# A change to a kernel

A Trainium2 kernel in Tile for eight cores. Each change is traced through the code before it is run; then its result is given, and at the end why.

## The inputs

The reference program's inputs, by name, type and shape, before any split over the cores:

~~~text
x: bfloat16 [128, 128, 512]
adj: bfloat16 [128, 128, 128]
L0_gnn_W: bfloat16 [8, 512, 64]
L0_gnn_b: bfloat16 [8, 64]
L0_gnn_a_self: bfloat16 [8, 64]
L0_gnn_a_neigh: bfloat16 [8, 64]
L1_gnn_W1: bfloat16 [1024, 512]
L1_gnn_b1: bfloat16 [1024]
L1_gnn_gamma: bfloat16 [1024]
L1_gnn_beta: bfloat16 [1024]
L1_gnn_W2: bfloat16 [512, 1024]
L1_gnn_b2: bfloat16 [512]
~~~

## The kernel

This version passes the check below.

~~~python
from concourse import mybir
import concourse.bass as bass
from concourse.libnrt import PhysicalAddress, get_dma_mask_from_physical, logical_to_physical_core_id
BF = mybir.dt.bfloat16
F32 = mybir.dt.float32
A = mybir.AluOpType
ACT = mybir.ActivationFunctionType
ET = mybir.EngineType
NB = 16
G = 2
NG = NB // G
SAFE = 50.0
RG = [list(range(8))]
def input_shard_spec():
    ax = ("core_a", "core_b", "hbm")
    return {"x": (ax, None, None), "adj": (ax, None, None)}
def kernel(tc, ins, outs):
    nc = tc.nc
    x, adj = ins["x"], ins["adj"]
    W, b0 = ins["L0_gnn_W"], ins["L0_gnn_b"]
    a_s, a_n = ins["L0_gnn_a_self"], ins["L0_gnn_a_neigh"]
    W1, b1 = ins["L1_gnn_W1"], ins["L1_gnn_b1"]
    gam, bet = ins["L1_gnn_gamma"], ins["L1_gnn_beta"]
    W2, b2 = ins["L1_gnn_W2"], ins["L1_gnn_b2"]
    out = outs[0]
    V, S, P_, T, SP = nc.vector, nc.scalar, nc.gpsimd, nc.tensor, nc.sync
    def bc(ap, shape):
        return ap.to_broadcast(shape)
    with (
        tc.tile_pool(name="const", bufs=1) as cp,
        tc.tile_pool(name="work", bufs=2) as wp,
        tc.tile_pool(name="ppz", bufs=2, space=bass.MemoryType.PSUM) as ppz,
        tc.tile_pool(name="pmm", bufs=2, space=bass.MemoryType.PSUM) as pmm,
        tc.tile_pool(name="slow", bufs=1) as sp,
        tc.tile_pool(name="pacc", bufs=1, space=bass.MemoryType.PSUM) as pacc,
        tc.tile_pool(name="php", bufs=2, space=bass.MemoryType.PSUM) as php,
        tc.tile_pool(name="dram", bufs=1, space=bass.MemoryType.DRAM) as dp,
    ):
        every = {ET.PE, ET.SP, ET.DVE, ET.Activation, ET.Pool}
        order = tc.manual_schedule(engines=every)
        order.__enter__()
        wz = cp.tile([128, 256], BF, name="wz")
        def keep_warm(n):
            pt = pacc.tile([128, 2, 512], F32, name="acc")
            for _ in range(n):
                T.matmul(pt[:, 0, 0:256], lhsT=wz[:, 0:128], rhs=wz[:], start=True, stop=True)
        ident = cp.tile([128, 128], BF, name="ident")
        identf = cp.tile([128, 128], F32, name="identf")
        V.memset(identf[:], 0.0)
        V.memset(wz[:], 0.5)
        keep_warm(9)
        P_.affine_select(out=identf[:], in_=identf[:], compare_op=A.not_equal, fill=1.0, base=0,
                         pattern=[[-1, 128]], channel_multiplier=1)
        V.tensor_copy(out=ident[:], in_=identf[:])
        ones1 = cp.tile([128, 1], BF, name="ones1")
        V.memset(ones1[:], 1.0)
        epsc = cp.tile([128, 1], F32, name="epsc")
        V.memset(epsc[:], 1e-5)
        mhalf = cp.tile([128, 1], F32, name="mhalf")
        V.memset(mhalf[:], -0.5)
        warm = cp.tile([128, 1], F32, name="warm")
        S.activation(out=warm[:], in_=epsc[:], func=ACT.Exp)
        Ab = cp.tile([128, 8, 2, 2], BF, name="Ab")
        V.memset(Ab[:], 0.0)
        w1 = cp.tile([128, NB, 2], BF, name="w1")
        V.memset(w1[:], 1.0)
        hTs = []
        for i in range(2):
            h_ = cp.tile([128, 8, G, 130], BF, name=f"hT{i}")
            V.memset(h_[:, :, :, 128:130], 1.0)
            hTs.append(h_)
        xs = [cp.tile([128, G, 512], BF, name=f"x{g}") for g in range(NG)]
        Wsb = cp.tile([128, 8, 4, 64], BF, name="Wsb")
        W1n = cp.tile([128, 8, 512], BF, name="W1n")
        W2n = cp.tile([128, 4, 1024], BF, name="W2n")
        b0B = cp.tile([128, 512], BF, name="b0B")
        b2B = cp.tile([128, 512], BF, name="b2B")
        An = cp.tile([128, NB, 128], BF, name="An")
        avec = cp.tile([16, 2, 64], BF, name="avec")
        cvec = cp.tile([24, 128], BF, name="cvec")
        wrow = cp.tile([NB, 128], BF, name="wrow")
        xv = x.rearrange("(g n) c d -> g c n d", n=G)
        adv = adj.rearrange("n c e -> c n e")
        W1v = W1.rearrange("(a p) d -> p a d", p=128)
        SP.dma_start(xs[0][:], xv[0])
        SP.dma_start(avec[0:8, :, :], bc(a_s[:, :].unsqueeze(1), [8, 2, 64]))
        SP.dma_start(avec[8:16, :, :], bc(a_n[:, :].unsqueeze(1), [8, 2, 64]))
        P_.dma_start(wrow[:], adj[:, 0, :])
        P_.dma_start(cvec[0:8, :], b1.rearrange("(k p) -> k p", p=128))
        P_.dma_start(cvec[8:16, :], gam.rearrange("(k p) -> k p", p=128))
        P_.dma_start(cvec[16:24, :], bet.rearrange("(k p) -> k p", p=128))
        SP.dma_start(Wsb[:].rearrange("p h k u -> p h (k u)"), W.rearrange("h (p k) u -> p h (k u)", k=4))
        SP.dma_start(An[:, 0:4, :], adv[:, 0:4, :])
        SP.dma_start(b0B[:], b0.rearrange("h u -> (h u)").partition_broadcast(128))
        SP.dma_start(xs[1][:], xv[1])
        SP.dma_start(W1n[:, 0:4, :], W1v[:, 0:4, :])
        SP.dma_start(W1n[:, 4:8, :], W1v[:, 4:8, :])
        SP.dma_start(xs[2][:], xv[2])
        SP.dma_start(xs[3][:], xv[3])
        SP.dma_start(W2n[:], W2.rearrange("(a p) h -> p a h", p=128))
        SP.dma_start(xs[4][:], xv[4])
        gsc = cp.tile([128, 8, 2], BF, name="gsc")
        rows = cp.tile([2, 512], BF, name="rows")
        sel = cp.tile([2, 2, 128], BF, name="sel")
        V.tensor_copy(out=sel[:], in_=bc(ident[0:2, 0:2].unsqueeze(2), [2, 2, 128]))
        xTs = [cp.tile([128, 4, G, 128], BF, name=f"xT{g}") for g in range(NG)]
        def xpose(g, act=False):
            for n in range(G):
                pt = ppz.tile([128, 4, 128], BF, name="pz") if n else pmm.tile([128, 4, 128], BF, name="mm")
                xk = xs[g][:, n, :].rearrange("p (f k) -> p k f", k=4)
                for k in range(4):
                    T.transpose(pt[:, k, :], xk[:, k, :], ident[:])
                if n == 0 or act:
                    S.copy(out=xTs[g][:, :, n, :], in_=pt[:])
                else:
                    V.tensor_copy(out=xTs[g][:, :, n, :], in_=pt[:])
        Wa = cp.tile([128, 4, 16], BF, name="Wa")
        WT = cp.tile([128, 4, 4, 128], BF, name="WT")
        ccol = cp.tile([128, 24], F32, name="ccol")
        def wa_part():
            pa_ = php.tile([128, 16], BF, name="hp")
            T.transpose(pa_[:], avec[:].rearrange("p a u -> p (a u)"), ident[0:16, 0:16])
            for k2 in range(2):
                rows = slice(64 * k2, 64 * k2 + 64)
                V.tensor_copy(out=Ab[rows, :, k2, :], in_=pa_[rows, :].rearrange("p (t h) -> p h t", t=2))
            for c in range(4):
                pt = ppz.tile([128, 4, 128], BF, name="pz") if c > 1 else pmm.tile([128, 4, 128], BF, name="mm")
                for m in range(4):
                    h, kp = 2 * c + m // 2, m % 2
                    T.transpose(pt[:, m, :], Wsb[:, h, 2 * kp:2 * kp + 2, :].rearrange("p k u -> p (k u)"), ident[:])
                if c % 2:
                    S.copy(out=WT[:, c], in_=pt[:])
                else:
                    V.tensor_copy(out=WT[:, c], in_=pt[:])
        def wa_sum():
            pw = php.tile([128, 8, 2, 4], F32, name="hp")
            for h in range(8):
                for kp in range(2):
                    T.matmul(pw[:, h, kp, :], lhsT=WT[:, h // 2, 2 * (h % 2) + kp, :],
                             rhs=Ab[:, h].rearrange("p k t -> p (k t)"), start=True, stop=True)
            for t in range(2):
                V.tensor_copy(out=Wa[:, :, 8 * t:8 * t + 8],
                              in_=pw[:].rearrange("p h kp (k t) -> p (kp k) h t", t=2)[:, :, :, t])
        sc = cp.tile([128, NB, 16], F32, name="sc")
        E8 = cp.tile([128, NB, 8, 2], BF, name="E8")
        E2 = cp.tile([128, NB, 8], BF, name="E2")
        Fb = [cp.tile([128, 4, 8, 128], BF, name=f"F{q}") for q in range(4)]
        def scores(b0_, nb):
            ps = php.tile([128, nb, 16], F32, name="hp")
            for j in range(nb):
                g, n = (b0_ + j) // G, (b0_ + j) % G
                for k in range(4):
                    T.matmul(ps[:, j, :], lhsT=xTs[g][:, k, n, :], rhs=Wa[:, k, :], start=k == 0, stop=k == 3)
            scs = cp.tile([128, nb, 8], F32, name=f"scs{b0_}")
            V.tensor_copy(out=scs[:], in_=ps[:, :, 0:8])
            V.tensor_copy(out=sc[:, b0_:b0_ + nb, :], in_=ps[:])
            return scs
        def factors(b0_, nb, scs):
            ns = slice(b0_, b0_ + nb)
            pst = php.tile([8 * nb, 128], F32, name="hp")
            T.transpose(pst[:], scs[:].rearrange("p a b -> p (a b)"), identf[:])
            Fr = cp.tile([8 * nb, 128], BF, name=f"Fr{b0_}")
            S.activation(out=Fr[:], in_=pst[:], func=ACT.Exp, scale=-0.8)
            S.activation(out=E8[:, ns], in_=bc(sc[:, ns, 8:16].unsqueeze(3), [128, nb, 8, 2]), func=ACT.Exp, scale=0.8)
            S.activation(out=E2[:, ns, :], in_=sc[:, ns, 8:16], func=ACT.Exp, scale=0.2)
            return Fr
        fds = {}
        def rows_out(b0_, nb, Fr):
            fds[b0_] = fd = dp.tile([8 * nb, 128], BF, name=f"fd{b0_}")
            SP.dma_start(fd[:], Fr[:])
        def rows_in(b0_, nb):
            fd = fds[b0_]
            for a in range(0, nb, 2):
                j = (b0_ + a) % 4
                SP.dma_start(Fb[b0_ // 4][:, j:j + 2].rearrange("p a h i -> p (a h i)"),
                             fd[8 * a:8 * a + 16, :].rearrange("a i -> (a i)").partition_broadcast(128))
        def rows_dma(b0_, nb, Fr):
            rows_out(b0_, nb, Fr)
            rows_in(b0_, nb)
        def rows_pe(b0_, Fr):
            for a in range(2):
                for hh in range(2):
                    pf = ppz.tile([128, 4, 128], F32, name="pz") if a else pmm.tile([128, 4, 128], F32, name="mm")
                    for m in range(4):
                        r = 8 * a + 4 * hh + m
                        T.matmul(pf[:, m, :], lhsT=bc(ident[0:16, r:r + 1], [16, 128]), rhs=Fr[:], start=True, stop=True)
                    (S.copy if hh else V.tensor_copy)(out=Fb[b0_ // 4][:, (b0_ + a) % 4, 4 * hh:4 * hh + 4, :], in_=pf[:])
        def flag_a(b0_, nb):
            mx = cp.tile([128, 1], F32, name=f"mx{b0_}")
            V.tensor_reduce(out=mx[:], in_=sc[:, b0_:b0_ + nb, :], axis=mybir.AxisListType.XY, op=A.max,
                            apply_absolute_value=True)
            return mx
        def flag_b(b0_, mx):
            pm = php.tile([1, 128], F32, name="hp")
            T.transpose(pm[:], mx[:], identf[:])
            mr = cp.tile([1, 1], F32, name=f"mr{b0_}")
            V.tensor_reduce(out=mr[:], in_=pm[:], axis=mybir.AxisListType.X, op=A.max)
            fl = cp.tile([1, 1], mybir.dt.int32, name=f"fl{b0_}")
            V.tensor_scalar(out=fl[:], in0=mr[:], scalar1=SAFE, scalar2=None, op0=A.is_le)
            return fl
        H = cp.tile([128, NB, 128], BF, name="H")
        HT = cp.tile([128, NB, 128], BF, name="HT")
        GT = cp.tile([128, NB, 128], BF, name="GT")
        Be = cp.tile([128, NB], F32, name="Be")
        G1 = cp.tile([128, NB], F32, name="G1")
        def guarded_recip(dst, src):
            msk = wp.tile([128, 4, 2], F32, name="msk")
            V.tensor_scalar(out=msk[:], in0=src, scalar1=0.0, scalar2=None, op0=A.is_gt)
            V.tensor_scalar(out=dst, in0=src, scalar1=1e-30, scalar2=None, op0=A.max)
            V.reciprocal(out=dst, in_=dst)
            V.tensor_tensor(out=dst, in0=dst, in1=msk[:], op=A.mult)
        def edge_w():
            pc = php.tile([128, NB], BF, name="hp")
            T.transpose(pc[:], wrow[:], ident[0:NB, 0:NB])
            V.tensor_copy(out=w1[:, :, 0], in_=pc[:])
        def small_cols():
            pc = php.tile([128, 24], BF, name="hp")
            T.transpose(pc[:], cvec[:], ident[0:24, 0:24])
            V.tensor_copy(out=ccol[:], in_=pc[:])
            V.tensor_scalar(out=gsc[:, :, 0], in0=ccol[:, 16:24], scalar1=0.5, scalar2=None, op0=A.mult)
            V.tensor_scalar(out=gsc[:, :, 1], in0=ccol[:, 8:16], scalar1=-1.0 / 1024, scalar2=None, op0=A.mult)
        def adj_h(q):
            ns = slice(4 * q, 4 * q + 4)
            V.tensor_scalar(out=H[:, ns, :], in0=An[:, ns, :], scalar1=0.0, scalar2=None, op0=A.not_equal)
        def adj_ht(q):
            ns = slice(4 * q, 4 * q + 4)
            p1 = pmm.tile([128, 4, 128], F32, name="mm")
            for j in range(4):
                T.matmul(p1[:, j, :], lhsT=H[:, 4 * q + j, :], rhs=ident[:], start=True, stop=True)
            S.copy(out=HT[:, ns, :], in_=p1[:])
        dgs, Us = {}, {}
        def adj_deg(q):
            ns = slice(4 * q, 4 * q + 4)
            pd = php.tile([128, 4, 4], F32, name="hp")
            for j in range(4):
                T.matmul(pd[:, j, 2:3], lhsT=H[:, 4 * q + j, :], rhs=ones1[:], start=True, stop=True)
                T.matmul(pd[:, j, 0:2], lhsT=HT[:, 4 * q + j, :], rhs=w1[:, 4 * q + j, :], start=True, stop=True)
            dd = wp.tile([128, 4, 2], F32, name="dd")
            guarded_recip(dd[:], pd[:, :, 0:3:2])
            V.tensor_copy(out=Be[:, ns], in_=dd[:, :, 1])
            V.tensor_tensor(out=G1[:, ns], in0=dd[:, :, 0], in1=pd[:, :, 1], op=A.mult)
            dg = wp.tile([128, 4, 128], BF, name="dg", bufs=2)
            for j in range(4):
                V.tensor_scalar(out=dg[:, j, :], in0=ident[:], scalar1=dd[:, j, 0:1], scalar2=None, op0=A.mult)
            dgs[q] = dg
        def adj_u_pe(q):
            dg = dgs.pop(q)
            Us[q] = p2 = ppz.tile([128, 4, 128], F32, name="pz")
            for j in range(4):
                T.matmul(p2[:, j, :], lhsT=H[:, 4 * q + j, :], rhs=dg[:, j, :], start=True, stop=True)
        def adj_u_out(q):
            ns = slice(4 * q, 4 * q + 4)
            p2 = Us.pop(q)
            U = wp.tile([128, 4, 128], BF, name="U", bufs=2)
            V.tensor_tensor(out=U[:], in0=p2[:], in1=bc(Be[:, ns].unsqueeze(2), [128, 4, 128]), op=A.mult)
            Us[q] = U
        def adj_u(q):
            adj_u_pe(q)
            adj_u_out(q)
        def adj_g(q):
            ns = slice(4 * q, 4 * q + 4)
            U = Us.pop(q)
            p3 = ppz.tile([128, 4, 128], F32, name="pz")
            for j in range(4):
                T.matmul(p3[:, j, :], lhsT=HT[:, 4 * q + j, :], rhs=U[:, j, :], start=True, stop=True)
            S.copy(out=GT[:, ns, :], in_=p3[:])
        W1T = cp.tile([128, 4, 1024], BF, name="W1T")
        W2T = cp.tile([128, 8, 512], BF, name="W2T")
        vB = cp.tile([128, 2, 512], BF, name="vB")
        def w1_t(hb):
            pt = php.tile([128, 4, 128], BF, name="hp") if hb % 2 else ppz.tile([128, 4, 128], BF, name="pz")
            for k in range(4):
                T.transpose(pt[:, k, :], W1n[:, hb, k * 128:(k + 1) * 128], ident[:])
            S.copy(out=W1T[:, :, hb * 128:(hb + 1) * 128], in_=pt[:])
        def w2_t(hb):
            pt = php.tile([128, 4, 128], BF, name="hp") if hb % 2 else ppz.tile([128, 4, 128], BF, name="pz")
            for o4 in range(4):
                T.transpose(pt[:, o4, :], W2n[:, o4, hb * 128:(hb + 1) * 128], ident[:])
            V.tensor_copy(out=W2T[:, hb, :], in_=pt[:].rearrange("p a b -> p (a b)"))
        def w1s(*hbs):
            for hb in hbs:
                w1_t(hb)
        def w2s(*hbs):
            for hb in hbs:
                w2_t(hb)
        def w2_rows():
            pr = php.tile([2, 512], F32, name="hp")
            for hb in range(8):
                T.matmul(pr[:], lhsT=gsc[:, hb, :], rhs=W2T[:, hb, :], start=hb == 0, stop=hb == 7)
            S.copy(out=rows[:], in_=pr[:])
        def w2_spread(t):
            pv = php.tile([128, 512], F32, name="hp")
            T.matmul(pv[:], lhsT=sel[:, t, :], rhs=rows[:], start=True, stop=True)
            S.copy(out=vB[:, t, :], in_=pv[:])
        def w2_centre(*hbs):
            for hb in hbs:
                if hb > 4:
                    S.activation(out=W2T[:, hb, :], in_=W2T[:, hb, :], func=ACT.Identity, scale=ccol[:, 8 + hb:9 + hb])
                    P_.tensor_tensor(out=W2T[:, hb, :], in0=W2T[:, hb, :], in1=vB[:, 1, :], op=A.add)
                else:
                    V.scalar_tensor_tensor(out=W2T[:, hb, :], in0=W2T[:, hb, :], scalar=ccol[:, 8 + hb:9 + hb],
                                           in1=vB[:, 1, :], op0=A.mult, op1=A.add)
        sT = dp.tile([NB, 16, 128], F32, name="sT")
        mT = dp.tile([NB, 8, 128], F32, name="mT")
        def guard(fl, b0_, nb, last):
            rv = nc.values_load(fl[0:1, 0:1], engines=[ET.DVE, ET.Activation, ET.SP], min_val=0, max_val=1)
            with tc.If(rv < 1):
                for b in range(b0_, b0_ + nb):
                    SP.dma_start(sT[b].rearrange("k j -> j k"), sc[:, b, :])
                    nBt = sp.tile([128, 8, 128], F32, name="sl0")
                    SP.dma_start(nBt[:].rearrange("p h j -> p (h j)"),
                                 sT[b, 8:16].rearrange("h j -> (h j)").partition_broadcast(128))
                    big = sp.tile([128, 128], F32, name="big")
                    V.tensor_scalar(out=big[:], in0=An[:, b, :], scalar1=0.0, scalar2=-1e30, op0=A.is_equal, op1=A.mult)
                    V.tensor_tensor(out=nBt[:], in0=nBt[:], in1=bc(big[:].unsqueeze(1), [128, 8, 128]), op=A.add)
                    m8 = sp.tile([128, 8], F32, name="m8")
                    V.tensor_reduce(out=m8[:], in_=nBt[:], axis=mybir.AxisListType.X, op=A.max)
                    V.tensor_tensor(out=m8[:], in0=m8[:], in1=sc[:, b, 0:8], op=A.add)
                    V.scalar_tensor_tensor(out=m8[:], in0=m8[:], scalar=0.2, in1=m8[:], op0=A.mult, op1=A.max)
                    SP.dma_start(mT[b].rearrange("h i -> i h"), m8[:])
                    sB = sp.tile([128, 8, 128], F32, name="sl0")
                    SP.dma_start(sB[:].rearrange("p h i -> p (h i)"),
                                 sT[b, 0:8].rearrange("h i -> (h i)").partition_broadcast(128))
                    mB = sp.tile([128, 8, 128], F32, name="sl1")
                    SP.dma_start(mB[:].rearrange("p h i -> p (h i)"), mT[b].rearrange("h i -> (h i)").partition_broadcast(128))
                    V.tensor_tensor(out=sB[:], in0=sB[:], in1=bc(sc[:, b, 8:16].unsqueeze(2), [128, 8, 128]), op=A.add)
                    V.scalar_tensor_tensor(out=sB[:], in0=sB[:], scalar=0.2, in1=sB[:], op0=A.mult, op1=A.max)
                    V.tensor_tensor(out=sB[:], in0=sB[:], in1=mB[:], op=A.subtract)
                    V.tensor_scalar(out=sB[:], in0=sB[:], scalar1=0.0, scalar2=None, op0=A.min)
                    S.activation(out=Fb[b // 4][:, b % 4], in_=sB[:], func=ACT.Exp)
                V.memset(E8[:, b0_:b0_ + nb], 0.0)
                V.memset(E2[:, b0_:b0_ + nb], 1.0)
                if last:
                    S.activation(out=warm[:], in_=epsc[:], func=ACT.Sqrt)
        stages = [dp.tile([8, 128 * 512], BF, name=f"stage{b}") for b in range(NB)]
        D = {}
        def tl(key, b, shape, dt=BF, bufs=2):
            D[key, b] = wp.tile(shape, dt, name=key, bufs=bufs)
            return D[key, b]
        def feats(b):
            g, n = b // G, b % G
            D["pf", b] = pf = pmm.tile([128, 512], F32, name="mm")
            for k in range(4):
                T.matmul(pf[:], lhsT=xTs[g][:, k, n, :], rhs=Wsb[:, :, k, :], start=k == 0, stop=k == 3)
            fr = tl("fr", b, [128, 8, 64])
            S.copy(out=fr[:], in_=pf[:].rearrange("p (h u) -> p h u", u=64))
        def bias(b):
            fb = tl("fb", b, [128, 512])
            P_.tensor_tensor(out=fb[:], in0=D["fr", b][:].rearrange("p h u -> p (h u)"), in1=b0B[:], op=A.add)
        def fe(b):
            if ("fb", b) not in D:
                bias(b)
            fb = D["fb", b]
            fe = tl("fe", b, [128, 8, 66], bufs=3)
            P_.tensor_copy(out=fe[:, :, 64], in_=E2[:, b, :])
            P_.tensor_tensor(out=fe[:, :, 0:64], in0=fb[:].rearrange("p (h u) -> p h u", u=64),
                             in1=bc(E2[:, b, :].unsqueeze(2), [128, 8, 64]), op=A.mult)
        def probs(b):
            Pm = tl("Pm", b, [128, 8, 128])
            V.tensor_tensor(out=Pm[:].rearrange("p h (i t) -> p h i t", t=2),
                            in0=Fb[b // 4][:, b % 4].rearrange("p h (i t) -> p h i t", t=2),
                            in1=bc(E8[:, b].unsqueeze(2), [128, 8, 64, 2]), op=A.max)
        def mask_probs(b):
            Pm = D["Pm", b]
            Pq = tl("Pq", b, [128, 8, 128])
            V.tensor_tensor(out=Pq[:], in0=Pm[:], in1=bc(HT[:, b, :].unsqueeze(1), [128, 8, 128]), op=A.mult)
        def attend(b):
            fe, Pq = D["fe", b], D["Pq", b]
            D["acc", b] = acc = pacc.tile([128, 2, 512], F32, name="acc")
            for h in range(8):
                T.matmul(acc[:, h // 4, (h % 4) * 65:(h % 4) * 65 + 65], lhsT=Pq[:, h, :], rhs=fe[:, h, 0:65], start=True, stop=True)
        def stats(key, b, z):
            V.bn_stats(out=tl(key + "s", b, [128, 6], F32)[:], in_=z)
        def aggr(key, b):
            V.bn_aggr(out=tl(key + "m", b, [128, 2], F32)[:], in_=D[key + "s", b][:])
        def root(key, b, var):
            r = tl(key + "r", b, [128, 1], F32)
            if key == "a" and b < 4:
                P_.tensor_scalar(out=r[:], in0=var, scalar1=1e-5, scalar2=None, op0=A.add)
                P_.tensor_tensor(out=r[:], in0=r[:], in1=mhalf[:], op=A.pow)
            else:
                S.activation(out=r[:], in_=var, func=ACT.Sqrt, bias=epsc[:])
        def rstd(key, b):
            r = D[key + "r", b]
            if key == "a" and b < 4:
                return r[:]
            V.reciprocal(out=r[:], in_=r[:])
            return r[:]
        def acc_out(b):
            rl = tl("rl", b, [128, 2, 256])
            S.activation(out=rl[:].rearrange("p a (h u) -> p a h u", u=64),
                         in_=D["acc", b][:, :, 0:260].rearrange("p a (h u) -> p a h u", u=65)[:, :, :, 0:64], func=ACT.Relu)
        def ln1_r(b):
            r = tl("r", b, [128, 2, 4, 2])
            with nc.allow_low_precision(reason="one rounding of the softmax scale, as fine as the bf16 rows it scales"):
                V.reciprocal(out=r[:], in_=bc(D["acc", b][:, :, 64:260:65].unsqueeze(3), [128, 2, 4, 2]))
        def ln1_t(b):
            V.tensor_tensor(out=tl("t", b, [128, 512])[:].rearrange("p (h i t) -> p h i t", h=8, t=2),
                            in0=D["rl", b][:].rearrange("p a (h i t) -> p (a h) i t", h=4, t=2),
                            in1=bc(D["r", b][:].rearrange("p a h t -> p (a h) t").unsqueeze(2), [128, 8, 32, 2]), op=A.mult)
        def ln1_z(b):
            V.tensor_tensor(out=tl("z1", b, [128, 512])[:], in0=D["t", b][:], in1=xs[b // G][:, b % G, :], op=A.add)
        def ln1_s(b):
            stats("a", b, D["z1", b][:])
        def ln1_g(b):
            aggr("a", b)
        def ln1_b(b):
            root("a", b, D["am", b][:, 1:2])
        def ln1_c(b):
            V.tensor_scalar(out=tl("y", b, [128, 512], bufs=5)[:], in0=D["z1", b][:], scalar1=D["am", b][:, 0:1],
                            scalar2=rstd("a", b), op0=A.subtract, op1=A.mult)
        def resid(b):
            rn, rn2 = tl("rn", b, [128, 512]), tl("rn2", b, [128, 512])
            S.activation(out=rn[:], in_=vB[:, 0, :], func=ACT.Identity, scale=G1[:, b:b + 1])
            P_.tensor_tensor(out=rn2[:], in0=rn[:], in1=b2B[:], op=A.add)
            P_.tensor_tensor(out=tl("yb", b, [128, 512], bufs=3)[:], in0=D["y", b][:], in1=rn2[:], op=A.add)
        def spread(b):
            g, n = b // G, b % G
            if n == 0:
                tl("GyT", g, [128, 4, G, 128])
            D["pg", b] = pg = php.tile([128, 4, 128], F32, name="hp")
            for k in range(4):
                T.matmul(pg[:, k, :], lhsT=D["y", b][:, k * 128:(k + 1) * 128], rhs=GT[:, b, :], start=True, stop=True)
        def spread_out(b):
            S.copy(out=D["GyT", b // G][:, :, b % G, :], in_=D["pg", b][:])
        def hidden(g, *hbs):
            hT, gy = hTs[g % 2], D["GyT", g]
            for hb in hbs:
                ph = php.tile([128, G * 128], F32, name="hp")
                for k in range(4):
                    T.matmul(ph[:], lhsT=W1T[:, k, hb * 128:(hb + 1) * 128], rhs=gy[:, k].rearrange("p n c -> p (n c)"),
                             start=k == 0, stop=k == 3)
                S.activation(out=hT[:, hb, :, 0:128], in_=ph[:].rearrange("p (n c) -> p n c", c=128), func=ACT.Relu,
                             bias=ccol[:, hb:hb + 1])
        def second_a(b):
            hT, n = hTs[b // G % 2], b % G
            D["pz", b] = pz = ppz.tile([128, 512], F32, name="pz")
            D["gr", b] = gr = php.tile([128, 129], F32, name="hp")
            for hb in range(4):
                T.matmul(pz[:], lhsT=hT[:, hb, n, 0:128], rhs=W2T[:, hb, :], start=hb == 0, stop=False)
            for hb in range(8):
                T.matmul(gr[:], lhsT=hT[:, hb, n, 0:128], rhs=hT[:, hb, n, 0:129], start=hb == 0, stop=hb == 7)
        def second_b(b):
            hT, n = hTs[b // G % 2], b % G
            for hb in range(4, 8):
                T.matmul(D["pz", b][:], lhsT=hT[:, hb, n, 0:128], rhs=W2T[:, hb, :], start=False, stop=hb == 7)
        def inner_s(b):
            tl("ss", b, [128, 4], F32)
            V.scalar_tensor_tensor(out=tl("junk", b, [128, 128])[:], in0=D["gr", b][:, 0:128], scalar=1.0 / 1024, in1=ident[:],
                                   op0=A.mult, op1=A.mult, accum_out=D["ss", b][:, 0:1])
            V.tensor_scalar(out=D["ss", b][:, 1:2], in0=D["gr", b][:, 128:129], scalar1=1.0 / 1024, scalar2=None, op0=A.mult)
        def inner_v(b):
            ss = D["ss", b]
            V.scalar_tensor_tensor(out=ss[:, 2:3], in0=ss[:, 1:2], scalar=ss[:, 1:2], in1=ss[:, 0:1], op0=A.mult, op1=A.subtract)
        def inner_m(b):
            ss = D["ss", b]
            V.tensor_scalar(out=ss[:, 2:3], in0=ss[:, 2:3], scalar1=-1.0, scalar2=0.0, op0=A.mult, op1=A.max)
        def inner_b(b):
            root("h", b, D["ss", b][:, 2:3])
        def inner_c(b):
            rstd("h", b)
        def scale_z(b):
            S.activation(out=tl("z", b, [128, 512])[:], in_=D["pz", b][:], func=ACT.Identity, scale=D["hr", b][:])
        def finish(b):
            D["pq", b] = pq = pmm.tile([128, 512], F32, name="mm")
            T.matmul(pq[:], lhsT=GT[:, b, :], rhs=D["z", b][:], start=True, stop=True)
        def ln2_q(b):
            q = tl("q", b, [128, 512])
            V.scalar_tensor_tensor(out=q[:], in0=D["yb", b][:], scalar=2.0, in1=D["pq", b][:], op0=A.mult, op1=A.add)
        def ln2_s(b):
            stats("q", b, D["q", b][:])
        def ln2_g(b):
            aggr("q", b)
        def ln2_b(b):
            root("q", b, D["qm", b][:, 1:2])
        def ln2_c(b):
            g, n = b // G, b % G
            if n == 0:
                tl("ot", g, [128, G, 512], bufs=3)
            V.tensor_scalar(out=D["ot", g][:, n, :], in0=D["q", b][:], scalar1=D["qm", b][:, 0:1], scalar2=rstd("q", b),
                            op0=A.subtract, op1=A.mult)
        ob = out.rearrange("(r b) c d -> r b c d", b=NB)
        def send(b):
            o = D["ot", b // G][:, b % G, :]
            for arm in tc.SwitchCoreId([ET.Pool, ET.SP], n=128):
                me = arm.logical % 8
                root = logical_to_physical_core_id(arm.logical - me, arm.node_id_4, trn_type="TRN2")
                if me == 0:
                    if b == 0:
                        cc.wait_entry_barrier(synchronizes=[s[:] for s in stages])
                    SP.dma_start(ob[0, b], o)
                    inc = 0
                    for r in range(1, 8):
                        src = logical_to_physical_core_id(arm.logical + r, arm.node_id_4, trn_type="TRN2")
                        inc += bin(get_dma_mask_from_physical(src, root)).count("1")
                    cc.wait_inc(cc.sems[b], inc, acquire=[stages[b][:]])
                    SP.dma_start(ob[1:8, b].rearrange("r c d -> r (c d)"), stages[b][1:8])
                else:
                    pa = PhysicalAddress.from_phys(root, node_id=arm.node_id_4)
                    cc.remote_dma(stages[b][me].rearrange("(c d) -> c d", c=128), o,
                                  remote_sem=cc.sems[b], pid=pa.pnc, routing_id=pa.rid,
                                  dma_engine_mask=get_dma_mask_from_physical(arm.pa.phys, root))
        def do(*steps):
            for f, b in steps:
                if 0 <= b < NB:
                    f(b)
        def hid(g, *hbs):
            if 0 <= g < NG:
                hidden(g, *hbs)
        def half_b2():
            V.tensor_scalar(out=b2B[:], in0=b2B[:], scalar1=0.5, scalar2=None, op0=A.mult)
        late = {}
        def flag2():
            late["mx"] = flag_a(4, 12)
        fill = {
            (0, 4): lambda: (adj_deg(1),),
            (0, 5): lambda: (adj_u(1), adj_h(2)),
            (1, 0): lambda: adj_g(1),
            (1, 2): lambda: adj_ht(2),
            (1, 5): lambda: adj_deg(2),
            (2, 1): lambda: (adj_u(2), adj_h(3)),
            (2, 3): lambda: adj_g(2),
            (3, 2): lambda: adj_ht(3),
            (3, 5): lambda: adj_deg(3),
            (4, 1): lambda: adj_u(3),
            (4, 3): lambda: adj_g(3),
        }
        def before():
            xpose(0)
            keep_warm(4)
            wa_part()
            edge_w()
            adj_h(0)
            adj_ht(0)
            wa_sum()
            adj_deg(0)
            do((feats, 0), (bias, 0))
            s0 = scores(0, 2)
            xpose(1)
            F0 = factors(0, 2, s0)
            s2 = scores(2, 2)
            mx = flag_a(0, 4)
            keep_warm(3)
            rows_pe(0, F0)
            fl = flag_b(0, mx)
            late["F2"] = factors(2, 2, s2)
            adj_u_pe(0)
            return fl
        def start():
            do((probs, 0), (mask_probs, 0), (fe, 0))
            adj_u_out(0)
            w1s(0)
            do((feats, 1), (bias, 1), (fe, 1))
            rows_out(2, 2, late["F2"])
            SP.dma_start(xs[5][:], xv[5])
            SP.dma_start(xs[6][:], xv[6])
            rows_in(2, 2)
            SP.dma_start(xs[7][:], xv[7])
            SP.dma_start(An[:, 4:16, :], adv[:, 4:16, :])
            SP.dma_start(b2B[:], b2[:].partition_broadcast(128))
            w1s(1)
            keep_warm(4)
            do((attend, 0), (acc_out, 0), (ln1_r, 0), (probs, 1), (mask_probs, 1))
            w1s(2, 3)
            adj_g(0)
            do((ln1_t, 0), (ln1_z, 0), (ln1_s, 0), (ln1_g, 0), (ln1_b, 0))
            w1s(4)
            do((attend, 1), (acc_out, 1), (ln1_r, 1))
            w1s(5)
            do((ln1_t, 1), (ln1_z, 1), (ln1_c, 0), (ln1_s, 1), (ln1_g, 1), (ln1_b, 1))
            w1s(6, 7)
            small_cols()
            xpose(2, True)
            keep_warm(8)
            do((spread, 0), (spread_out, 0), (feats, 2), (fe, 2))
            w2s(0, 1)
            keep_warm(4)
            do((ln1_c, 1), (spread, 1), (spread_out, 1), (probs, 2), (mask_probs, 2))
        def first():
            w2s(2, 3)
            hid(0, 0, 1)
            xpose(3, True)
            hid(0, 2, 3)
            do((attend, 2), (acc_out, 2), (probs, 3), (mask_probs, 3), (ln1_r, 2), (feats, 3), (fe, 3))
            w2s(4, 5)
            hid(0, 4, 5)
            w2s(6, 7)
            do((ln1_t, 2), (ln1_z, 2), (ln1_s, 2), (ln1_g, 2), (ln1_b, 2))
            hid(0, 6, 7)
            w2_rows()
            s4 = scores(4, 4)
            do((attend, 3), (acc_out, 3), (ln1_r, 3), (ln1_c, 2))
            w2_spread(1)
            xpose(4, True)
            w2_centre(0, 5, 1)
            do((ln1_t, 3), (ln1_z, 3), (ln1_s, 3), (ln1_g, 3), (ln1_b, 3))
            rows_dma(4, 4, factors(4, 4, s4))
            w2_centre(6, 2, 3)
            xpose(5, True)
            do((second_a, 0))
            s8 = scores(8, 4)
            xpose(6, True)
            w2_centre(7, 4)
            do((inner_s, 0), (inner_v, 0), (inner_m, 0), (ln1_c, 3))
            rows_dma(8, 4, factors(8, 4, s8))
            xpose(7)
            do((second_b, 0))
            s12 = scores(12, 4)
            mx = flag_a(4, 12)
            rows_dma(12, 4, factors(12, 4, s12))
            late["fl"] = flag_b(4, mx)
            do((inner_b, 0))
            w2_spread(0)
            half_b2()
            adj_h(1)
            adj_ht(1)
            do((resid, 0))
        def group(g):
            def slot(i):
                fill.get((g, i), lambda: None)()
            a, b = g * G, g * G + 1
            a1, b1, a2, b2, a0, b0_ = a + 2, b + 2, a + 4, b + 4, a - 2, b - 2
            last = g >= NG - 1
            if g:
                do((fe, b1))
            slot(0)
            hid(g, 0, 1)
            slot(6)
            do((attend, a1), (acc_out, a1), (ln1_r, a1))
            if g < NG:
                do((ln2_b, a0), (ln2_c, a0), (send, a0))
            do((ln1_t, a1), (ln1_z, a1))
            slot(1)
            hid(g, 2, 3)
            do((finish, b0_), (ln2_q, b0_), (ln1_s, a1), (ln2_s, b0_), (ln1_g, a1), (ln2_g, b0_))
            hid(g, 4, 5)
            if last:
                do((ln2_b, b0_), (ln2_c, b0_), (send, b0_))
            slot(2)
            do((attend, b1), (acc_out, b1))
            hid(g, 6, 7)
            do((ln1_b, a1), (ln1_r, b1), (ln1_c, a1), (ln1_t, b1), (ln1_z, b1))
            if not last:
                do((ln2_b, b0_))
            do((resid, a))
            slot(3)
            do((second_a, a), (inner_s, a), (ln1_s, b1), (inner_v, a), (ln1_g, b1))
            if not last:
                do((ln2_c, b0_), (send, b0_))
            do((inner_m, a), (ln1_b, b1), (inner_b, a), (second_b, a))
        def group_b(g):
            def slot(i):
                fill.get((g, i), lambda: None)()
            a, b = g * G, g * G + 1
            a1, b1, a2, b2, a0, b0_ = a + 2, b + 2, a + 4, b + 4, a - 2, b - 2
            last = g >= NG - 1
            slot(4)
            do((spread, a1), (spread_out, a1), (feats, a2), (probs, a2), (ln1_c, b1), (inner_c, a), (scale_z, a))
            do((fe, a2), (mask_probs, a2))
            do((second_a, b), (inner_s, b))
            if last:
                do((inner_v, b), (inner_m, b), (inner_b, b), (finish, a), (ln2_q, a), (ln2_s, a), (second_b, b), (resid, b), (inner_c, b), (scale_z, b),
                   (ln2_g, a), (ln2_b, a), (ln2_c, a), (send, a))
                return
            do((spread, b1), (spread_out, b1), (inner_v, b), (resid, b), (second_b, b), (inner_m, b),
               (inner_b, b), (probs, b2), (inner_c, b), (mask_probs, b2), (scale_z, b))
            slot(5)
            do((finish, a), (ln2_q, a), (ln2_s, a), (ln2_g, a), (feats, b2))
        fl0 = before()
        order.__exit__(None, None, None)
        guard(fl0, 0, 4, False)
        with tc.manual_schedule(engines=every):
            start()
            first()
        guard(late["fl"], 4, 12, True)
        with tc.collective(replica_groups=RG, shared_outs=[s[:] for s in stages], sems=NB) as cc:
            with tc.manual_schedule(engines=every):
                group_b(0)
                for g in range(1, NG + 1):
                    group(g)
                    group_b(g)
~~~

## The check

Each version is built for the chip and then run in the instruction-level simulator with its race detector on. The run must end, and the outputs must be finite and agree with the reference within bounds. A version can fail by a data race, a semaphore race, a deadlock, NaN or inf, wrong values, a read of memory that it has not written, or a refusal by the build. The simulator fills memory that was never written with NaN and refuses most reads of bytes that still belong to an earlier tile. Tile gives a tile its slot at its first write; tiles of one tag take their slots in the order in which the code first writes them, while other ready work may be reordered; a deadlock over slots is found when the kernel is built.

## Change 1, to the kernel above

~~~diff
--- before.py
+++ after.py
@@ -292,17 +292,15 @@
             pv = php.tile([128, 512], F32, name="hp")
             T.matmul(pv[:], lhsT=sel[:, t, :], rhs=rows[:], start=True, stop=True)
             S.copy(out=vB[:, t, :], in_=pv[:])
-        def w2_centre(*hbs):
+        def w2_scale():
+            for hb in range(8):
+                V.tensor_scalar(out=W2T[:, hb, :], in0=W2T[:, hb, :], scalar1=ccol[:, 8 + hb:9 + hb], scalar2=None, op0=A.mult)
+        def w2_centre(e, *hbs):
             for hb in hbs:
-                if hb > 4:
-                    S.activation(out=W2T[:, hb, :], in_=W2T[:, hb, :], func=ACT.Identity, scale=ccol[:, 8 + hb:9 + hb])
-                    P_.tensor_tensor(out=W2T[:, hb, :], in0=W2T[:, hb, :], in1=vB[:, 1, :], op=A.add)
-                else:
-                    V.scalar_tensor_tensor(out=W2T[:, hb, :], in0=W2T[:, hb, :], scalar=ccol[:, 8 + hb:9 + hb],
-                                           in1=vB[:, 1, :], op0=A.mult, op1=A.add)
+                e.tensor_tensor(out=W2T[:, hb, :], in0=W2T[:, hb, :], in1=vB[:, 1, :], op=A.add)
         sT = dp.tile([NB, 16, 128], F32, name="sT")
         mT = dp.tile([NB, 8, 128], F32, name="mT")
-        def guard(fl, b0_, nb, last):
+        def guard(fl, b0_, nb):
             rv = nc.values_load(fl[0:1, 0:1], engines=[ET.DVE, ET.Activation, ET.SP], min_val=0, max_val=1)
             with tc.If(rv < 1):
                 for b in range(b0_, b0_ + nb):
@@ -330,8 +328,7 @@
                     S.activation(out=Fb[b // 4][:, b % 4], in_=sB[:], func=ACT.Exp)
                 V.memset(E8[:, b0_:b0_ + nb], 0.0)
                 V.memset(E2[:, b0_:b0_ + nb], 1.0)
-                if last:
-                    S.activation(out=warm[:], in_=epsc[:], func=ACT.Sqrt)
+        late = {"exp": True}
         stages = [dp.tile([8, 128 * 512], BF, name=f"stage{b}") for b in range(NB)]
         D = {}
         def tl(key, b, shape, dt=BF, bufs=2):
@@ -375,14 +372,15 @@
             V.bn_aggr(out=tl(key + "m", b, [128, 2], F32)[:], in_=D[key + "s", b][:])
         def root(key, b, var):
             r = tl(key + "r", b, [128, 1], F32)
-            if key == "a" and b < 4:
+            if late.get("exp"):
+                late["pool", key, b] = True
                 P_.tensor_scalar(out=r[:], in0=var, scalar1=1e-5, scalar2=None, op0=A.add)
                 P_.tensor_tensor(out=r[:], in0=r[:], in1=mhalf[:], op=A.pow)
             else:
                 S.activation(out=r[:], in_=var, func=ACT.Sqrt, bias=epsc[:])
         def rstd(key, b):
             r = D[key + "r", b]
-            if key == "a" and b < 4:
+            if ("pool", key, b) in late:
                 return r[:]
             V.reciprocal(out=r[:], in_=r[:])
             return r[:]
@@ -459,6 +457,11 @@
             root("h", b, D["ss", b][:, 2:3])
         def inner_c(b):
             rstd("h", b)
+        def centre_z(b):
+            V.tensor_copy(out=tl("hs", b, [128, 1], F32)[:], in_=D["gr", b][:, 128:129])
+            zc = tl("zc", b, [128, 512], F32)
+            V.scalar_tensor_tensor(out=zc[:], in0=vB[:, 1, :], scalar=D["hs", b][:], in1=D["pz", b][:], op0=A.mult, op1=A.add)
+            D["pz", b] = zc
         def scale_z(b):
             S.activation(out=tl("z", b, [128, 512])[:], in_=D["pz", b][:], func=ACT.Identity, scale=D["hr", b][:])
         def finish(b):
@@ -509,14 +512,13 @@
                 hidden(g, *hbs)
         def half_b2():
             V.tensor_scalar(out=b2B[:], in0=b2B[:], scalar1=0.5, scalar2=None, op0=A.mult)
-        late = {}
         def flag2():
             late["mx"] = flag_a(4, 12)
         fill = {
-            (0, 4): lambda: (adj_deg(1),),
-            (0, 5): lambda: (adj_u(1), adj_h(2)),
-            (1, 0): lambda: adj_g(1),
-            (1, 2): lambda: adj_ht(2),
+            (1, 0): lambda: adj_deg(1),
+            (1, 1): lambda: adj_u(1),
+            (1, 3): lambda: (adj_g(1), adj_h(2)),
+            (1, 4): lambda: adj_ht(2),
             (1, 5): lambda: adj_deg(2),
             (2, 1): lambda: (adj_u(2), adj_h(3)),
             (2, 3): lambda: adj_g(2),
@@ -579,42 +581,51 @@
         def first():
             w2s(2, 3)
             hid(0, 0, 1)
-            xpose(3, True)
+            xpose(3)
+            do((probs, 3), (mask_probs, 3))
             hid(0, 2, 3)
-            do((attend, 2), (acc_out, 2), (probs, 3), (mask_probs, 3), (ln1_r, 2), (feats, 3), (fe, 3))
+            do((attend, 2), (acc_out, 2), (ln1_r, 2), (feats, 3), (fe, 3))
             w2s(4, 5)
             hid(0, 4, 5)
+            do((ln1_t, 2), (ln1_z, 2))
             w2s(6, 7)
-            do((ln1_t, 2), (ln1_z, 2), (ln1_s, 2), (ln1_g, 2), (ln1_b, 2))
+            xpose(4)
+            do((ln1_s, 2), (ln1_g, 2), (ln1_b, 2))
             hid(0, 6, 7)
+            s4 = scores(4, 4)
+            do((attend, 3), (acc_out, 3), (ln1_r, 3))
             w2_rows()
-            s4 = scores(4, 4)
-            do((attend, 3), (acc_out, 3), (ln1_r, 3), (ln1_c, 2))
-            w2_spread(1)
-            xpose(4, True)
-            w2_centre(0, 5, 1)
-            do((ln1_t, 3), (ln1_z, 3), (ln1_s, 3), (ln1_g, 3), (ln1_b, 3))
+            xpose(5, True)
+            w2_scale()
+            do((ln1_c, 2), (ln1_t, 3), (ln1_z, 3), (ln1_s, 3), (ln1_g, 3), (ln1_b, 3))
             rows_dma(4, 4, factors(4, 4, s4))
-            w2_centre(6, 2, 3)
-            xpose(5, True)
             do((second_a, 0))
             s8 = scores(8, 4)
+            w2_spread(1)
+            do((inner_s, 0), (inner_v, 0), (inner_m, 0), (inner_b, 0), (second_b, 0))
             xpose(6, True)
-            w2_centre(7, 4)
-            do((inner_s, 0), (inner_v, 0), (inner_m, 0), (ln1_c, 3))
             rows_dma(8, 4, factors(8, 4, s8))
-            xpose(7)
-            do((second_b, 0))
+            do((centre_z, 0), (ln1_c, 3), (spread, 2), (spread_out, 2))
+            xpose(7, True)
+            do((second_a, 1), (inner_c, 0), (scale_z, 0))
             s12 = scores(12, 4)
             mx = flag_a(4, 12)
             rows_dma(12, 4, factors(12, 4, s12))
             late["fl"] = flag_b(4, mx)
-            do((inner_b, 0))
+            do((spread, 3), (spread_out, 3), (inner_s, 1), (inner_v, 1), (inner_m, 1), (second_b, 1))
             w2_spread(0)
             half_b2()
+            do((feats, 4), (bias, 4))
+        def rest():
+            late["exp"] = False
+            do((fe, 4), (probs, 4), (mask_probs, 4))
+            do((centre_z, 1), (inner_b, 1))
+            do((resid, 0), (feats, 5), (fe, 5), (inner_c, 1), (scale_z, 1), (probs, 5), (mask_probs, 5), (resid, 1))
             adj_h(1)
             adj_ht(1)
-            do((resid, 0))
+            do((finish, 0), (ln2_q, 0), (ln2_s, 0), (ln2_g, 0))
+            w2_centre(P_, 5, 6, 7)
+            w2_centre(V, 0, 1, 2, 3, 4)
         def group(g):
             def slot(i):
                 fill.get((g, i), lambda: None)()
@@ -668,14 +679,14 @@
             do((finish, a), (ln2_q, a), (ln2_s, a), (ln2_g, a), (feats, b2))
         fl0 = before()
         order.__exit__(None, None, None)
-        guard(fl0, 0, 4, False)
+        guard(fl0, 0, 4)
         with tc.manual_schedule(engines=every):
             start()
             first()
-        guard(late["fl"], 4, 12, True)
+        guard(late["fl"], 4, 12)
         with tc.collective(replica_groups=RG, shared_outs=[s[:] for s in stages], sems=NB) as cc:
             with tc.manual_schedule(engines=every):
-                group_b(0)
+                rest()
                 for g in range(1, NG + 1):
                     group(g)
                     group_b(g)
~~~

### Trace

1. Hunks in order.
   - `w2_scale` (new): scales W2T by ccol in place on Vector. `w2_centre(e, ...)` now only adds `vB[:, 1, :]`.
   - `guard` loses `last` and the Sqrt warm-up. `late` moves up with "exp" set.
   - `root`/`rstd` choose the Pool path by `late["exp"]` and record ("pool", key, b).
   - `centre_z` (new): tags hs and zc (float32, 2 slots each); reads gr, pz and vB; rebinds D["pz", b].
   - `fill`: adj_deg(1), adj_u(1), adj_g(1), adj_h(2) and adj_ht(2) move into groups 1 and 1b.
   - `first` is reordered (tags hp, pz, mm). `rest` (new) replaces `group_b(0)` and takes over `adj_h(1)` and `adj_ht(1)`.

2. Is the algebra of the late centring right? `w2_rows()` stands before `w2_scale()`, so rows[1] = -(1/1024)·sum of gamma·W2 over unscaled W2T. `second_a` and `second_b` for blocks 0 and 1 follow the scaling and precede `w2_centre` in `rest`. `centre_z` adds vB[:,1]·hs, with hs = gr[:,128], the sum of the 1024 hidden values. That equals (h − mean)·gamma·W2. Blocks 2 and up run from `group(1)` on, after `w2_centre(P_, 5, 6, 7)` and `w2_centre(V, 0, 1, 2, 3, 4)`, which together cover 0 to 7 once. The values agree.

3. Are the operands of `centre_z` legal? in0=vB and scalar=hs are in SBUF; in1=pz is the only PSUM tensor input, and the Trainium skill's PSUM page allows one per Vector instruction. hs is copied out of PSUM first. The Pool form of `w2_centre` reads W2T and vB, both in SBUF, so Pool touches no PSUM. `scale_z` then reads zc, which `centre_z` wrote under D["pz", b].

4. Can the hp slots (2) deadlock? gr0 is held from `second_a(0)` until `centre_z(0)`. Between them scores(8), w2_spread(1) and the pst of factors(8) all take hp. Strict rotation would put w2_spread(1) on gr0's slot, while `centre_z(0)` needs the vB it makes. Allocation is from the free slots, however. The unchanged text shows it as well: there pz0 is held from `second_a(0)` past `xpose(6)` and `xpose(7)`, both of which take pz, before `second_b(0)`; two slots suffice only if the freed one is reused. So scores(8), w2_spread(1) and pst pass through the second slot in turn, each emptied by a reader written before the next.

5. The same for gr1, held until `centre_z(1)` in `rest`: scores(12), pst, flag_b's pm, spread(3) and w2_spread(0) follow one another through the other slot, and each reader is written directly behind it. `guard` allocates no PSUM. For pz, pz0 ends at `centre_z(0)`, ahead of `xpose(7)`; pz1 ends at `centre_z(1)`, ahead of `adj_u(1)` in group 1. For mm, feats(4), feats(5), adj_ht(1) and finish(0) each have their evacuation after them. No cycle appears.

6. Work slots. y has 5 and holds 0 to 3. yb has 3 and holds 0 and 1. GyT has 2. fe is written for 5 in `rest` and once more by `group(1)`, where `if g: do((fe, b1))` gives b1 = 5. The third fe slot is free because attend(2) and attend(3) are done. The second fe(5) reads fb 5, which is still live, and writes the same values. This is redundant work only.

7. Space, per partition. Const: xs 16384, xTs 16384, Fb 32768, W1n/W2n/W1T/W2T 32768, hTs 8320, Wsb/WT/An/H/HT/GT 24576, and vB, b0B, b2B, rows and the small ones about 12100; about 143300 in all. Work: Pm and Pq 8192, ot 6144, y 5120, GyT 4096, fe 3168, yb 3072, dg and U 4096, fr and fb 4096, rl 2048, t and z1 4096, rn and rn2 4096, z and q 4096, junk 512, zc 4096 and small ones near 800; about 57700. Slow: 4096+4096+512+32 = 8736. The sum is about 209700, against about 208 KiB. It fits by about 3 KiB.

8. `root`: late["exp"] is True through `start` and `first`, so a0 to a3 and h0 take the Pool power. `rest` sets it False, and inner_b(1) takes Sqrt then reciprocal. `rstd` follows the recorded key. `inner_c(0)` returns r untouched, and r was written by Pool in `first`. ss[:,2] is clamped at 0 by `inner_m` and eps is added, so no bad power arises.

9. Who writes HT before `mask_probs(4)`? That step reads `bc(HT[:, b, :].unsqueeze(1), ...)`, here HT[:, 4, :]. The only writer of HT is `S.copy(out=HT[:, ns, :], in_=p1[:])` in `adj_ht(q)`, with ns = 4q to 4q+3. `before` calls `adj_ht(0)`, covering columns 0 to 3. `start` and `first` call no other `adj_ht`; the former `adj_h(1)` / `adj_ht(1)` at the end of `first` now fall under `def rest():`. There the order is `do((fe, 4), (probs, 4), (mask_probs, 4))`, then a list containing `(mask_probs, 5)`, then `adj_h(1)`, `adj_ht(1)`.

10. Could another order rescue it? Dependencies are taken in program order: the read is traced first, so the later copy becomes a write-after-read and waits for the Vector reads. `manual_schedule` also keeps each engine's written order. Blocks 4 and 5 therefore read 2 × 256 bytes per partition of HT that nothing has written. HT is a const tile with its own tag and bufs=1, so no earlier tile owned the bytes, and they hold the simulator's NaN fill.

11. The following step: `V.tensor_tensor(out=Pq[:], in0=Pm[:], in1=..., op=A.mult)` multiplies finite Pm by NaN, so Pq for 4 and 5 is NaN. attend(4) in `group(1)` feeds it through acc, r, z1 and y into the output. Blocks 6 and 7 read HT after `adj_ht(1)` and are sound.

12. Remaining moves: adj_deg(1) in (1,0), adj_u(1) in (1,1) and adj_g(1) in (1,3) precede spread(4) in `group_b(1)`. adj_ht(2) in (1,4) precedes mask_probs(8) in `group_b(2)`. G1[:, 4] is ready for resid(4) in `group(2)`. These are in order.

13. Weighing: the build shows no slot cycle and no overflow. The certain fault on every schedule is the mask read of HT[:, 4] and HT[:, 5] ahead of `adj_ht(1)`. Since never-written bytes are filled with NaN and belong to no earlier tile, the forecast is a NaN in Pq, carried on to the output. A report as an unwritten read is the second possibility.

Verdict before the run: it produces NaN or inf (chance of passing: 3 in 100).

### Result

The version read memory that it had not written, or went out of bounds.

~~~text
concourse.bass_interp.WorkerFailure: Worker process crashed during simulation: 1 (exit code 1), 2 (exit code 1), 3 (exit code 1), 4 (exit code 1), 5 (exit code 1), 6 (exit code 1), 7 (exit code 1), 8 (exit code 1)
Worker 1 raised RuntimeError: Attempt to read data for sbuf tensor HT_211 (id: 56) accessed memory that's uninitialized
(The other workers' errors are in this exception's `raised`, and on stderr.)
~~~

## Trying a fix

Step 9 found this: HT_211 in the message is HT, and `mask_probs(4)` and `mask_probs(5)` in `rest` read its blocks 4 and 5 before `adj_ht(1)` writes them. The simulator refused the unwritten read outright. `adj_h(1)` and `adj_ht(1)` must come first in `rest`.

~~~diff
--- before.py
+++ after.py
@@ -619,9 +619,9 @@
         def rest():
             late["exp"] = False
+            adj_h(1)
+            adj_ht(1)
             do((fe, 4), (probs, 4), (mask_probs, 4))
             do((centre_z, 1), (inner_b, 1))
             do((resid, 0), (feats, 5), (fe, 5), (inner_c, 1), (scale_z, 1), (probs, 5), (mask_probs, 5), (resid, 1))
-            adj_h(1)
-            adj_ht(1)
             do((finish, 0), (ln2_q, 0), (ln2_s, 0), (ln2_g, 0))
             w2_centre(P_, 5, 6, 7)
~~~

HT blocks 4 to 7 are now written before either mask reads them, from An loaded in `start`. The one new PSUM demand at that point is an mm tile, and feats(4) has its evacuation written before it. No tile is added, so the space total stands. Later blocks keep their writers ahead of their readers. The remaining risk is a second fault in `rest` or group 1 that the crash hid, such as the repeated fe(5) or the late centring. Chance of passing: 88 in 100.

The patched version passed the check.

The run confirms that with `adj_h(1)` and `adj_ht(1)` ahead of `mask_probs(4)` the check passes; the patched version was not run on a chip. It cures the fault. The cause's "must come first in `rest`" is too strong: the end of `first`, or between `(probs, 4)` and `(mask_probs, 4)`, also precedes the reads. What it gives up is that `probs(4)` now follows `adj_h(1)` in Vector's written order.

## Why change 1 failed

The deciding rule, that unwritten bytes may as a rule not be read, comes from the check and the message. The order comes from the code. The earlier passing kernel called `adj_h(1)` and `adj_ht(1)` at the end of `first`, ahead of `mask_probs(4)` in `group_b(0)`.

On a chip (not run) blocks 4 and 5 would be multiplied by whatever those SBUF bytes held before `adj_ht(1)`, so nothing would make the results right.

The trace in hindsight. The real cause was reached: step 9 decided it. The way the failure shows was missed.

Steps 11 and 13 are false on that: "so Pq for 4 and 5 is NaN" and "the forecast is a NaN in Pq". The simulator refused the read of HT itself, so no Pq for block 4 was produced. Step 13 kept the unwritten read only as "the second possibility".

The failing version got past the build, which settles the slot and space doubts of steps 4, 5 and 7 for the simulator's build. Step 4 rested on inference about the allocator. The patched version's pass shows that the late centring of step 2 and the repeated fe(5) of step 6 stay within what the check accepts.

To carry over. When a change moves a read of a tile that is filled in parts, or a call that fills one of the parts, list for each slice which call writes it, and check that this call precedes the first read of that slice. In this simulator, for a Vector read of never-written bytes of an SBUF tile, expect an uninitialized-read error at the reader rather than a NaN further on.
